# A change to a kernel

A Trainium2 kernel in raw Bass for eight cores. Each change is traced through the code before it is run; then its result is given, and at the end why.

## The inputs

From the reference program:

~~~python
kernel_name = 'mk_xattn_ffn_d1_seqx_r4_f18d63'
~~~

The reference program's inputs, by name, type and shape, before any split over the cores:

~~~text
x: float32 [32, 112, 256]
ctx_1024: float32 [32, 375, 256]
L0_xattn_ln_l_w: float32 [256]
L0_xattn_ln_l_b: float32 [256]
L0_xattn_ln_c_w: float32 [256]
L0_xattn_ln_c_b: float32 [256]
L0_xattn_Wq: float32 [256, 1024]
L0_xattn_Wkv: float32 [256, 2048]
L0_xattn_Wo: float32 [1024, 256]
L0_xattn_bo: float32 [256]
L0_ffn_w1_w: float32 [1024, 256]
L0_ffn_w1_s: float32 [1024]
L0_ffn_w2_w: float32 [1024, 256]
L0_ffn_w2_s: float32 [1024]
L0_ffn_h1_w: float32 [1024, 1024]
L0_ffn_h1_s: float32 [1024]
L0_ffn_h2_w: float32 [1024, 1024]
L0_ffn_h2_s: float32 [1024]
L0_ffn_w3_w: float32 [256, 1024]
L0_ffn_w3_s: float32 [256]
~~~

## The kernel

This version passes the check below. Parts that the changes do not touch are left out, as marked.

~~~python
from contextlib import ExitStack
import numpy as np
import concourse.bass as bass
from concourse import mybir
ALU = mybir.AluOpType
ACT = mybir.ActivationFunctionType
F32 = mybir.dt.float32
F32R = mybir.dt.float32r
I32 = mybir.dt.int32
U16 = mybir.dt.uint16
CORES = 8
B, NQ, DIM = 32, 112, 256
E = B // CORES
SK, H, D = 375, 16, 64
INNER = H * D
HID = 1024
P = 128
KC = DIM // P
SC, SP_ = 3, SK // 3
SKE = SK + 1
PAIRS = H // 2
QUADS = H // 4
# ... lines 23 to 26 left out
CLIP = 11.0
MAGIC = 1597463007.0
NEWTON = 3
ROWS = E * NQ
EARLY_ROWS = (E - 1) * NQ
HC = HID // P
# ... lines 33 to 36 left out
LOOK = 1024
# ... lines 38 to 44 left out
def units_of_iteration(e):
# ... lines 46 to 48 left out
    for j in range(QUADS):
        units += [("K", e + 1, 2 * j), ("K", e + 1, 2 * j + 1)]
        if j:
            units.append(("O", e, j - 1))
        if j == 1:
            units += [("V", e + 1) + hc for hc in V_LOW]
        if e == E - 2 and 2 <= j < E:
            units.append(("T", j - 2))
    units += [("V", e + 1, 1, 0), ("V", e + 1, 1, 1)]
    if e == E - 2:
        units.append(("Z", 0))
    units += [("O", e, 3), ("V", e + 1, 1, 2)]
    if e < E - 2:
        units += [("X", e + 2, k) for k in range(KC)]
    return units + [("W", e)]
PROLOGUE = ([("X", 0, k) for k in range(KC)] + [("K", 0, m) for m in range(PAIRS)]
            + [("V", 0) + hc for hc in V_LOW + V_HIGH[:1]] + [("L", k) for k in range(KC)]
            + [("V", 0) + hc for hc in V_HIGH[1:]] + [("Q", m) for m in range(PAIRS)] + [("X", 1, k) for k in range(KC)])
FF_UNITS = ([(g, m) for m in range(HC) for g in "GH"] + [("M", m) for m in range(HC - 1)] + [("Z", 1)]
            + [("M", HC - 1)] + [("N", m) for m in range(HC)] + [("F", r) for r in range(E)])
ORDER = PROLOGUE + [u for e in range(E) for u in units_of_iteration(e)] + FF_UNITS
PLACE = {u: n for n, u in enumerate(ORDER)}
assert len(PLACE) == len(ORDER)
# ... lines 72 to 84 stand in the diff
    v, h, t = work[0], work[1], work[2]
    eps, minus_half, one_half_more = const[0], const[1], const[2]
    pool_ops = nc.gpsimd
    pool_ops.tensor_tensor(v, var, eps, ALU.add).then_inc(newton, 1)
    pool.wait_ge(newton, first + 1)
    pool_ops.tensor_tensor(h, v, minus_half, ALU.mult).then_inc(newton, 1)
    pool_ops.tensor_scalar(out.bitcast(I32), v.bitcast(I32), -0.5, MAGIC, ALU.mult, ALU.add).then_inc(newton, 1)
    for k in range(NEWTON):
# ... lines 93 to 100 left out
        last = k == NEWTON - 1
        pool_ops.tensor_tensor(out, out, t, ALU.mult).then_inc(done if last else newton, 1)
NEWTON_OPS = 3 + 4 * NEWTON - 1
def inverse_root_on_vector(nc, dve, out, var, work, newton, first, done):
# ... lines 105 to 109 left out
    for k in range(NEWTON):
# ... lines 111 to 116 left out
        last = k == NEWTON - 1
        nc.vector.scalar_tensor_tensor(out=out, in0=t, scalar=1.5, in1=out, op0=ALU.add, op1=ALU.mult
                                       ).then_inc(done if last else newton, 1)
VECTOR_OPS = 3 + 3 * NEWTON - 1
def inverse_root_of_column(nc, dve, out, var, work, newton, first, done):
# ... lines 122 to 126 left out
    for k in range(NEWTON):
# ... lines 128 to 131 left out
        last = k == NEWTON - 1
        nc.vector.scalar_tensor_tensor(out=out, in0=t, scalar=1.5, in1=out, op0=ALU.add, op1=ALU.mult
                                       ).then_inc(done if last else newton, 1)
COLUMN_OPS = 3 + 2 * NEWTON - 1
def program(nc, io, out):
    ff_copy = nc.dram_tensor("ff_copy", [P, FF_COLS], F32, kind="Internal").ap()
    with ExitStack() as ctx:
# ... lines 139 to 141 left out
        place = {"next": base}
        def size(shape):
            return 4 * int(np.prod(shape[1:]))
        def sb(name, shape, dt=F32):
            at = place["next"]
            place["next"] = at + (size(shape) + 31) // 32 * 32
            assert place["next"] <= base + 53000 * 4, (name, place["next"] - base)
            return nc.alloc_sbuf_tensor_at(name, shape, dt, offset=at)
        def over(start, *tensors):
            at, made = start, []
            for name, shape, dt in tensors:
                made.append(nc.alloc_sbuf_tensor_at(name, shape, dt, offset=at))
                at += (size(shape) + 31) // 32 * 32
            return made, at
        def sem(name):
            return ctx.enter_context(nc.semaphore(name))
        wkv_at = place["next"]
        wkv_hi = sb("wkv_hi", [P, KC, 2 * INNER], F32R)
        wkv_lo = sb("wkv_lo", [P, KC, 2 * INNER], F32R)
        wo_hi = sb("wo_hi", [P, PAIRS, DIM], F32R)
        wo_lo = sb("wo_lo", [P, PAIRS, DIM], F32R)
        ctx_at = place["next"]
        ctx_in = sb("ctx_in", [SP_, SC, DIM])
        ctx_n = sb("ctx_n", [SP_, SC, DIM])
        ctx_f = sb("ctx_f", [P, KC, SK])
        ctx_end = place["next"]
# ... lines 168 to 177 stand in the diff
        v_at = place["next"]
        v = sb("v", [SP_, SC, H, D1])
        probs_at = place["next"]
        probs = sb("probs", [SP_, 2, SC, 4 * NQ])
        o = sb("o", [NQ, 2, 4 * D])
        oT_hi = sb("oT_hi", [P, PAIRS, NQ], F32R)
        oT_lo = sb("oT_lo", [P, PAIRS, NQ], F32R)
        v_end = place["next"]
# ... lines 186 to 191 left out
        ff_scales = s1, s2, t1, t2 = [sb(name, [P, HC]) for name in FF_SCALES]
        stats = sb("stats", [P, SC, 6])
        mv = sb("mv", [P, SC, 2])
        rstd = sb("rstd", [P, SC, 1])
# ... lines 196 to 231 left out
        def early_part(name, chunks):
            first = W_FIRST[name]
            return early[:, first:first + W_COLS[name]].rearrange("p (k n) -> p k n", k=chunks)
        w1, w2, h1 = early_part("w1", KC), early_part("w2", KC), early_part("h1", HC)
        banks = ctx.enter_context(nc.psum_tensor("banks", [P, 8, 512], F32))
        scores, mixed = banks[:, SCORES:MIXED, :], banks[:, MIXED:, :]
        kv_in = [sem("kv_in%d" % n) for n in range(KV_PARTS)]
        wo_in, wq_in, bo_in, s3_in = sem("wo_in"), sem("wq_in"), sem("bo_in"), sem("s3_in")
        lnc_in, lnl_in = sem("lnc_in"), sem("lnl_in")
        scales_in, scaled = sem("scales_in"), sem("scaled")
        heads = [sem("head%d" % n) for n in range(KV_PARTS)]
        tails = [sem("tail%d" % n) for n in range(KV_PARTS)]
        wq_head, wq_cut = sem("wq_head"), sem("wq_cut")
        wo_head, wo_cut = sem("wo_head"), sem("wo_cut")
        set_up, ident_set, zeros_set = sem("set_up"), sem("ident_set"), sem("zeros_set")
        ctx0_loaded = [sem("ctx0_loaded%d" % c) for c in range(SC)]
        ctx_loaded, x_loaded = sem("ctx_loaded"), sem("x_loaded")
        stats_done, mv_ready, rstd_ready, ctx_normed = sem("stats_done"), sem("mv_ready"), sem("rstd_ready"), sem("ctx_normed")
        x_stats_done, x_mv_ready, x_rstd_ready = sem("x_stats_done"), sem("x_mv_ready"), sem("x_rstd_ready")
        x_normed1, x_normed2, x_biased = sem("x_normed1"), sem("x_normed2"), sem("x_biased")
        newton, column_newton, vector_newton = sem("newton"), sem("column_newton"), sem("vector_newton")
# ... lines 253 to 259 stand in the diff
            "x1_ready", "x1_stats", "x1_mv", "x1_rstd", "x1_normed"))
        ff_copied, early_in, h2_in, w3_in = sem("ff_copied"), sem("early_in"), sem("h2_in"), sem("w3_in")
        looked, low_ready, inexact_set = sem("looked"), sem("low_ready"), sem("inexact_set")
        gated_heads, hidden_heads, hidden_ready = sem("gated_heads"), sem("hidden_heads"), sem("hidden_ready")
        scaled_rows, summed, stored = sem("scaled_rows"), sem("summed"), sem("stored")
        emptied = {"A": act_emptied, "D": dve_emptied, "Y": x1_ready}
        def wait_ready(eng, unit):
            eng.wait_ge(unit_ready, PLACE[unit] + 1)
        def wait_emptied(eng, unit, engine):
            eng.wait_ge(emptied[engine], count(engine, unit))
        def bank(unit):
            if unit in WIDE:
                return banks[:, WIDE.index(unit) % 8, :]
            if unit in RING:
                return banks[:, RING.index(unit) % 3, :]
            if unit[0] == "O":
                return mixed[:, unit[2] % 2, 4 * D1:]
            if unit[0] == "W":
                return mixed[:, 0, :]
            return banks[:, FF_BANKS[FF_UNITS.index(unit) % 8], :]
        GATED, MIDDLE, LAST = 0, HC, 2 * HC
        with nc.Block() as block:
            @block.sync
            def _(sp):
                def load_ctx(e):
                    sp.wait_ge(ctx_normed, e * SC)
                    sp.dma_start(ctx_in[:], io["ctx"][e]).then_inc(ctx_loaded, 16)
                def load_kv(n):
                    w = slice(n * KV_COLS, (n + 1) * KV_COLS)
                    sp.dma_start(raw_kv[:, :, w], io["wkv"][:, :, w]).then_inc(kv_in[n], 16)
                def copy_ff(first, end):
                    sp.dma_start(ff_copy[:, first:end], io["ff"][:, first:end]).then_inc(ff_copied, 16)
                for c in range(SC):
                    sp.dma_start(ctx_in[:, c, :], io["ctx"][0, :, c, :]).then_inc(ctx0_loaded[c], 16)
                load_kv(0)
                for t, name in ((lnc_w, "lnc_w"), (lnc_b, "lnc_b")):
                    sp.dma_start(t[:], io[name]).then_inc(lnc_in, 16)
                sp.dma_start(x[:], io["x"].rearrange("e n d -> n e d")).then_inc(x_loaded, 16)
# ... lines 298 to 300 left out
                sp.dma_start(raw_q[:], io["wq"]).then_inc(wq_in, 16)
                load_ctx(1)
                sp.dma_start(raw_o[:], io["wo"]).then_inc(wo_in, 16)
                sp.dma_start(bo_rows[:], io["bo"].partition_broadcast(P)).then_inc(bo_in, 16)
                sp.dma_start(s3_rows[:], io["s3"].partition_broadcast(P)).then_inc(s3_in, 16)
                for t, name in zip(ff_scales, FF_SCALES):
                    sp.dma_start(t[:], io[name]).then_inc(scales_in, 16)
# ... lines 308 to 310 left out
                for n in range(KV_PARTS):
                    sp.wait_ge(tails[n], 1)
                sp.wait_ge(wo_cut, 1)
                wait_ready(sp, ("Q", PAIRS - 1))
                sp.wait_ge(ff_copied, 32)
                sp.dma_start(early[:], ff_copy[:, 0:EARLY]).then_inc(early_in, 16)
                load_ctx(3)
                sp.wait_ge(early_in, 16)
                copy_ff(EARLY, FF_COLS)
                sp.wait_ge(ff_copied, 48)
# ... lines 321 to 327 stand in the diff
                roots_done = {"n": 0}
                def roots(out, mean_var, n, ready, at_least, done):
                    pool.wait_ge(ready, at_least)
                    inverse_root(nc, pool, out[:], mean_var[:, :, 1:2], [const[:, 0:n, k:k + 1] for k in range(3)],
                                 [work[:, 0:n, k:k + 1] for k in range(3)], newton, NEWTON_OPS * roots_done["n"], done)
# ... lines 333 to 352 stand in the diff
                    nc.gpsimd.tensor_tensor(wkv_lo[:, :, w], raw_kv[:, :, w], wkv_hi[:, :, w], ALU.subtract
                                            ).then_inc(tails[n], 1)
                nc.gpsimd.memset(ident[:], 0.0).then_inc(ident_set, 1)
                pool.wait_ge(ident_set, 1)
                nc.gpsimd.affine_select(out=ident[:], in_=ident[:], compare_op=ALU.not_equal, fill=1.0,
                                        base=0, pattern=[[-1, P]], channel_multiplier=1).then_inc(ident_set, 1)
                for k, c in enumerate((EPS, -0.5, 1.5)):
                    nc.gpsimd.memset(const[:, :, k:k + 1], c).then_inc(set_up, 1)
# ... lines 361 to 370 stand in the diff
                tail(2)
                roots(x_rstd2, x_mv2, E, x_mv_ready, 2 * E, x_rstd_ready)
                pool.wait_ge(wq_head, 1)
# ... lines 374 to 393 stand in the diff
                    for _ in range(n):
                        nc.tensor.matmul(mixed[:, 1, 0:P], ident[:], ident[:], start=True, stop=True)
                def open_unit(unit):
                    before = None
                    if unit in WIDE:
                        if WIDE.index(unit) >= 8:
                            before = WIDE[WIDE.index(unit) - 8]
                    elif RING.index(unit) >= 3:
                        before = RING[RING.index(unit) - 3]
                    else:
                        before = [u for n, u in enumerate(WIDE) if n % 8 == RING.index(unit)][-1]
                    if before is not None:
                        wait_emptied(pe, before, readers(before)[-1])
                    return bank(unit)
                def in_three(out, terms, start=True, stop=True):
                    passes = [(a, b) for sh, sl, mh, ml in terms for a, b in ((sh, mh), (sh, ml), (sl, mh))]
                    for n, (a, b) in enumerate(passes):
                        last = nc.tensor.matmul(out, a, b, start=start and n == 0, stop=stop and n == len(passes) - 1)
                    return last
                def transpose_ctx(e):
                    for k in range(KC):
                        ps = open_unit(("X", e, k))
                        if k == 0:
                            pe.wait_ge(ctx_normed, SC * (e + 1))
                        for c in range(SC):
                            last = nc.tensor.transpose(ps[:, c * SP_:(c + 1) * SP_], ctx_n[:, c, k * P:(k + 1) * P],
                                                       ident[0:SP_, 0:SP_])
                        last.then_inc(unit_ready, 1)
                def transpose_latents():
                    for k in range(KC):
                        ps = open_unit(("L", k))
                        pe.wait_ge(x_normed2, E)
                        for e in range(E):
                            last = nc.tensor.transpose(ps[:, e * NQ:(e + 1) * NQ], x_n2[:, e, k * P:(k + 1) * P],
                                                       ident[0:NQ, 0:NQ])
                        last.then_inc(unit_ready, 1)
                def project_k(e, pairs):
                    spaces = [open_unit(("K", e, m)) for m in pairs]
                    for k in range(KC):
                        if 0 in pairs:
                            wait_emptied(pe, ("X", e, k), "D")
                        for m, ps in zip(pairs, spaces):
                            w = slice(m * P, (m + 1) * P)
                            last = in_three(ps[:, 0:SKE], [(wkv_hi[:, k, w], wkv_lo[:, k, w], ctxT_hi[:, k, :], ctxT_lo[:, k, :])],
                                            start=k == 0, stop=k == KC - 1)
                            if k == KC - 1:
                                last.then_inc(unit_ready, 1)
                def project_v(e, half, c):
                    w = slice(INNER + half * 512, INNER + (half + 1) * 512)
                    ps = open_unit(("V", e, half, c))
                    s = slice(c * SP_, (c + 1) * SP_)
                    in_three(ps[0:SP_, :], [(ctxT_hi[:, k, s], ctxT_lo[:, k, s], wkv_hi[:, k, w], wkv_lo[:, k, w])
                                            for k in range(KC)]).then_inc(unit_ready, 1)
                def project_q(m):
                    ps = open_unit(("Q", m))
                    w = slice(m * P, (m + 1) * P)
                    for k in range(KC):
                        if m == 0:
                            pe.wait_ge(x_split, k + 1)
                        last = in_three(ps[:, 0:ROWS], [(wq_hi[:, k, w], wq_lo[:, k, w], xT_hi[:, k, :], xT_lo[:, k, :])],
# ... lines 454 to 473 stand in the diff
                            wait_emptied(pe, ("V", e) + hc, readers(("V", e) + hc))
                    if j >= 2:
                        wait_emptied(pe, ("O", e, j - 2), "D")
                    elif e:
                        if j == 1:
                            wait_emptied(pe, ("O", e - 1, 3), "D")
                        else:
                            wait_emptied(pe, ("W", e - 1), "Y")
                    pe.wait_ge(clipped, 12 * e + 3 * j + SC)
                    for h in range(4):
                        if h == 2 and between is not None:
                            transpose_o(e, between)
                        for c in range(SC):
                            last = nc.tensor.matmul(mixed[0:NQ, j % 2, h * D1:(h + 1) * D1],
                                                    probs[:, j % 2, c, h * NQ:(h + 1) * NQ], v[:, c, 4 * j + h, :],
                                                    start=c == 0, stop=c == SC - 1)
                    last.then_inc(mixed_ready, 1)
                def transpose_o(e, j):
                    ps = bank(("O", e, j))
                    pe.wait_ge(o_normed, QUADS * e + j + 1)
                    for n in range(2):
                        last = nc.tensor.transpose(ps[:, n * NQ:(n + 1) * NQ], o[:, j % 2, n * P:(n + 1) * P],
                                                   ident[0:NQ, 0:NQ])
                    last.then_inc(unit_ready, 1)
                def project_o(e, pairs):
                    ps = bank(("W", e))
                    wait_emptied(pe, ("O", e, max(QUADS - 2, pairs[-1] // 2)), "D")
                    last = in_three(ps[0:NQ, 0:DIM], [(oT_hi[:, m, :], oT_lo[:, m, :], wo_hi[:, m, :], wo_lo[:, m, :])
                                                      for m in pairs], start=0 in pairs, stop=PAIRS - 1 in pairs)
                    if PAIRS - 1 in pairs:
                        last.then_inc(unit_ready, 1)
                def transpose_rows(e):
                    ps = open_unit(("T", e))
                    pe.wait_ge(x1_normed, e + 1)
                    for k in range(KC):
                        last = nc.tensor.transpose(ps[:, k * NQ:(k + 1) * NQ], x1_n[:, e, k * P:(k + 1) * P],
                                                   ident[0:NQ, 0:NQ])
                    last.then_inc(unit_ready, 1)
                def sum_low_bits(i):
                    ps = open_unit(("Z", i)) if i == 0 else open_ff(("Z", i))
                    pe.wait_ge(low_ready, i + 1)
                    nc.tensor.matmul(ps[0:1, 0:1], low_seen[:, i:i + 1], ones[:], start=True, stop=True).then_inc(unit_ready, 1)
                def open_ff(unit):
                    n = FF_UNITS.index(unit)
                    if n in (0, 1, 7):
                        before = RING[-1 if n == 7 else n - 3]
                        wait_emptied(pe, before, readers(before)[-1])
                    elif n < 5:
                        pe.wait_ge(exp_done, 12 * E)
                    elif n == 5:
                        wait_emptied(pe, ("O", E - 1, 3), "D")
                    elif n == 6:
                        wait_emptied(pe, ("W", E - 1), "Y")
                    else:
                        before = FF_UNITS[n - 8]
                        wait_emptied(pe, before, readers(before))
                    return bank(unit)
                def iteration(e):
                    for j in range(QUADS):
# ... lines 533 to 564 left out
                def last_attention_and_first_products(exact):
# ... lines 566 to 591 left out
                    before, now = slice(0, EARLY_ROWS), slice(EARLY_ROWS, ROWS)
# ... lines 593 to 596 left out
                    wait_emptied(pe, ("T", e), "A")
                    for u in gates[0:2]:
                        gate_unit(u, now, (0,))
                    wait_emptied(pe, ("T", e), "D")
                    for n, u in enumerate(gates):
# ... lines 602 to 605 left out
                        else:
                            gate_unit(u, slice(0, ROWS)).then_inc(unit_ready, 1)
                    hidden("M", h1, act_a, GATED, w_of, x_of)
                def hidden(name, w, part, ready, w_of, x_of):
                    for ms in [(0, 1)] + [(m,) for m in range(2, HC)]:
# ... lines 611 to 613 left out
                        for k in range(HC):
                            if ms[0] == 0:
                                pe.wait_ge(hidden_ready, ready + k + 1)
# ... lines 617 to 620 left out
                def last_products(exact):
# ... lines 622 to 633 left out
                    pe.wait_ge(hidden_ready, LAST + HC)
                    for r in range(E):
                        for k in range(HC // 2, HC):
                            last = down(r, k)
                        last.then_inc(unit_ready, 1)
# ... lines 639 to 642 left out
                pe.wait_ge(zeros_set, 2)
# ... lines 644 to 647 left out
                for n, hc in enumerate(V_LOW + V_HIGH):
                    if n % SC == 0:
                        pe.wait_ge(tails[2 + n // SC], 1)
                    project_v(0, *hc)
                    if n == SC:
                        transpose_latents()
                pe.wait_ge(wq_cut, 1)
# ... lines 655 to 661 stand in the diff
                low = pe.value_load(inexact[0:1, 0:1])
                with pe.If(low > 0):
                    last_attention_and_first_products(exact=False)
                with pe.Else():
# ... lines 666 to 675 left out
            def _(act):
                def empty_ctx(e):
                    for k in range(KC):
                        wait_ready(act, ("X", e, k))
                        nc.scalar.activation(ctx_f[:, k, :], bank(("X", e, k))[:, 0:SK], ACT.Identity,
# ... lines 681 to 687 stand in the diff
                        wait_ready(act, u)
                        nc.scalar.copy(v[:, c, 8 * half:8 * half + 8, 0:D],
                                       bank(u)[0:SP_, :].rearrange("p (h d) -> p h d", d=D)).then_inc(act_emptied, 1)
                def empty_o(e, j):
                    wait_ready(act, ("O", e, j))
                    nc.scalar.copy(oT_hi[:, 2 * j:2 * j + 2, :],
# ... lines 694 to 701 stand in the diff
                    wait_ready(act, ("T", e))
                    nc.scalar.copy(f_hi[:, :, e * NQ:(e + 1) * NQ],
                                   bank(("T", e))[:, 0:KC * NQ].rearrange("p (k n) -> p k n", n=NQ)).then_inc(act_emptied, 1)
                def head(n):
                    act.wait_ge(kv_in[n], 16)
                    w = slice(n * KV_COLS, (n + 1) * KV_COLS)
                    nc.scalar.copy(wkv_hi[:, :, w], raw_kv[:, :, w]).then_inc(heads[n], 1)
                act.wait_ge(exp_loaded, 1)
                nc.scalar.activation(idle[:], idle[:], ACT.Exp).then_inc(exp_loaded, 1)
# ... lines 711 to 713 left out
                head(0)
                act.wait_ge(lnc_in, 32)
                empty_ctx(0)
                head(1)
                head(2)
                act.wait_ge(lnl_in, 32)
                nc.scalar.mul(lnl_w[:], lnl_w[:], float(D) ** -0.5).then_inc(scaled, 1)
                nc.scalar.mul(lnl_b[:], lnl_b[:], float(D) ** -0.5).then_inc(scaled, 1)
                for m in range(PAIRS):
# ... lines 723 to 725 left out
                    if m == 5:
                        act.wait_ge(wq_in, 16)
                        nc.scalar.copy(wq_hi[:], raw_q[:]).then_inc(wq_head, 1)
                for n, hc in enumerate(V_LOW + V_HIGH):
                    empty_v(("V", 0) + hc)
                    if n == SC:
                        act.wait_ge(scaled, 2)
                        for k in range(KC):
                            wait_ready(act, ("L", k))
                            nc.scalar.activation(xT_f[:, k, :], bank(("L", k))[:, 0:ROWS], ACT.Identity,
                                                 scale=lnl_w[:, k:k + 1], bias=lnl_b[:, k:k + 1]).then_inc(act_emptied, 1)
                for m in range(PAIRS):
                    wait_ready(act, ("Q", m))
                    nc.scalar.copy(q_full[:, m, :], bank(("Q", m))[:, 0:ROWS]).then_inc(act_emptied, 1)
                    if m == 2:
                        act.wait_ge(wo_in, 16)
                        nc.scalar.copy(wo_hi[:], raw_o[:]).then_inc(wo_head, 1)
# ... lines 743 to 770 left out
                def silu(m):
                    wait_ready(act, ("G", m))
                    if m >= 2:
                        wait_emptied(act, ("H", m - 2), "D")
                    nc.scalar.activation(gate[:, m % 2, :], bank(("G", m))[:, 0:ROWS], ACT.Silu,
                                         scale=s1[:, m:m + 1]).then_inc(act_emptied, 1)
                def gated_head(m):
                    wait_emptied(act, ("H", m), "D")
                    nc.scalar.copy(a_hi[:, m, :], full[:, m % 2, :]).then_inc(gated_heads, 1)
# ... lines 780 to 785 left out
                for name, s, stage in (("M", t1, MIDDLE), ("N", t2, LAST)):
                    for m in range(HC):
                        wait_ready(act, (name, m))
                        act.wait_ge(hidden_ready, stage + m - 1)
                        nc.scalar.activation(full[:, m % 2, :], bank((name, m))[:, 0:ROWS], ACT.Gelu,
                                             scale=s[:, m:m + 1]).then_inc(act_emptied, 1)
# ... lines 792 to 796 left out
            def _(dve):
                def ctx_stats(e):
                    if e:
                        dve.wait_ge(ctx_loaded, 16 * e)
                    for c in range(SC):
                        if e == 0:
                            dve.wait_ge(ctx0_loaded[c], 16)
                        nc.vector.bn_stats(stats[0:SP_, c, :], ctx_in[:, c, :]).then_inc(stats_done, 1)
                    dve.wait_ge(stats_done, SC * (e + 1))
                    for c in range(SC):
                        nc.vector.bn_aggr(mv[0:SP_, c, :], stats[0:SP_, c, :]).then_inc(mv_ready, 1)
                def normalise_ctx(e):
                    if e:
                        dve.wait_ge(rstd_ready, e)
                        wait_ready(dve, ("X", e - 1, KC - 1))
                    else:
                        dve.wait_ge(mv_ready, SC)
# ... lines 814 to 816 left out
                    for c in range(SC):
                        nc.vector.tensor_scalar(ctx_n[:, c, :], ctx_in[:, c, :], mv[0:SP_, c, 0:1], rstd[0:SP_, c, :],
                                                ALU.subtract, ALU.mult).then_inc(ctx_normed, 1)
                def split_ctx(e, chunks=range(KC)):
                    for k in chunks:
                        wait_emptied(dve, ("X", e, k), "A")
                        nc.vector.tensor_copy(ctxT_hi[:, k, 0:SK], ctx_f[:, k, :]).then_inc(head_done, 1)
                        dve.wait_ge(head_done, KC * e + k + 1)
                        nc.vector.tensor_tensor(ctxT_lo[:, k, 0:SK], ctx_f[:, k, :], ctxT_hi[:, k, 0:SK],
                                                ALU.subtract).then_inc(dve_emptied, 1)
# ... lines 827 to 831 left out
                    for e in range(E):
                        nc.vector.bn_aggr(mean_var[0:NQ, e, :], x_stats[0:NQ, e, :]).then_inc(x_mv_ready, 1)
                def normalise_latents(out, source, turn, mean_var, root, done):
                    dve.wait_ge(x_rstd_ready, turn + 1)
# ... lines 836 to 846 stand in the diff
                        wait_ready(dve, u)
                        nc.vector.tensor_copy(v[:, c, 8 * half:8 * half + 8, 0:D],
                                              bank(u)[0:SP_, :].rearrange("p (h d) -> p h d", d=D)
                                              ).then_inc(dve_emptied, 1)
                def tail_o(e, j):
                    u = ("O", e, j)
                    wait_emptied(dve, u, "A")
                    ps = bank(u)[:, 0:2 * NQ].rearrange("p (m n) -> p m n", n=NQ)
# ... lines 855 to 862 stand in the diff
                    n = QUADS * e + j + 1
                    dve.wait_ge(mixed_ready, n)
                    ps = mixed[0:NQ, j % 2, 0:4 * D1].rearrange("p (h d) -> p h d", d=D1)
                    nc.vector.reciprocal(rden[:, j % 2], ps[:, :, D:D1]).then_inc(rden_ready, 1)
                    dve.wait_ge(rden_ready, n)
                    nc.vector.tensor_tensor(o[:, j % 2, :].rearrange("p (h d) -> p h d", d=D),
                                            ps[:, :, 0:D], rden[:, j % 2].to_broadcast([NQ, 4, D]), ALU.mult
                                            ).then_inc(o_normed, 1)
                def finish(e):
                    wait_ready(dve, ("W", e))
                    if e == 0:
                        dve.wait_ge(x_biased, E)
                    nc.vector.tensor_tensor(x[:, e, :], bank(("W", e))[0:NQ, 0:DIM], x[:, e, :], ALU.add).then_inc(x1_ready, 1)
                def normalise_rows(e):
# ... lines 877 to 884 left out
                    nc.vector.tensor_scalar(x1_n[:, e, :], x[:, e, :], x_mv[0:NQ, 0, 0:1], x_rstd[0:NQ, 0, :],
                                            ALU.subtract, ALU.mult).then_inc(x1_normed, 1)
                def tail_rows(e):
                    wait_emptied(dve, ("T", e), "A")
                    s = slice(e * NQ, (e + 1) * NQ)
                    nc.vector.tensor_tensor(f_lo[:, :, s], bank(("T", e))[:, 0:KC * NQ].rearrange("p (k n) -> p k n", n=NQ),
                                            f_hi[:, :, s], ALU.subtract).then_inc(dve_emptied, 1)
                def look(n, weights):
                    half = weights.bitcast(U16).rearrange("p (n w) -> p n w", w=2)[:, :, 0]
                    nc.vector.tensor_reduce(low_parts[:, n:n + 1], half, mybir.AxisListType.X, ALU.max).then_inc(looked, 1)
# ... lines 895 to 898 left out
                def look_late(n):
# ... lines 900 to 902 left out
                    if n < HC:
                        part = h2_tile[:, n, :]
                    else:
                        rows = LOOK // DIM
                        part = w3_tile[:, (n - HC) * rows:(n - HC + 1) * rows, :].rearrange("p k n -> p (k n)")
# ... lines 908 to 913 left out
                def set_inexact(i):
                    wait_ready(dve, ("Z", i))
                    nc.vector.tensor_copy(inexact[0:1, i:i + 1], bank(("Z", i))[0:1, 0:1]).then_inc(dve_emptied, 1)
                    wait_emptied(dve, ("Z", i), "D")
                    nc.vector.memset(idle[:], 0.0).then_inc(inexact_set, 1)
                def tail(n):
                    dve.wait_ge(heads[n], 1)
                    w = slice(n * KV_COLS, (n + 1) * KV_COLS)
                    nc.vector.tensor_tensor(wkv_lo[:, :, w], raw_kv[:, :, w], wkv_hi[:, :, w], ALU.subtract
# ... lines 923 to 929 left out
                normalise_ctx(0)
                dve.wait_ge(x_loaded, 16)
                latent_stats(x)
                split_ctx(0, range(1))
# ... lines 934 to 947 stand in the diff
                ctx_stats(1)
                empty_v(("V", 0, 1, 0))
                for k in range(KC):
                    wait_emptied(dve, ("L", k), "A")
                    nc.vector.tensor_copy(xT_hi[:, k, :], xT_f[:, k, :]).then_inc(x_head, 1)
                    dve.wait_ge(x_head, k + 1)
                    nc.vector.tensor_tensor(xT_lo[:, k, :], xT_f[:, k, :], xT_hi[:, k, :], ALU.subtract).then_inc(x_split, 1)
                normalise_ctx(1)
                dve.wait_ge(wo_head, 1)
                nc.vector.tensor_tensor(wo_lo[:], raw_o[:], wo_hi[:], ALU.subtract).then_inc(wo_cut, 1)
                split_ctx(1)
# ... lines 959 to 966 stand in the diff
                            if j == 0:
                                ctx_stats(e + 2)
                            if j == 1:
                                normalise_ctx(e + 2)
# ... lines 971 to 1013 left out
                def gated(m):
                    wait_ready(dve, ("H", m))
                    wait_emptied(dve, ("G", m), "A")
                    if m >= 2:
                        dve.wait_ge(hidden_ready, GATED + m - 1)
                    nc.vector.scalar_tensor_tensor(out=full[:, m % 2, :], in0=bank(("H", m))[:, 0:ROWS], scalar=s2[:, m:m + 1],
                                                   in1=gate[:, m % 2, :], op0=ALU.mult, op1=ALU.mult).then_inc(dve_emptied, 1)
# ... lines 1021 to 1032 left out
                for name, dst, stage in (("M", act_b, 0), ("N", act_a, 1)):
                    for m in range(HC):
                        wait_emptied(dve, (name, m), "A")
                        nc.vector.tensor_copy(dst[0][:, m, :], full[:, m % 2, :]).then_inc(hidden_heads, 1)
                        dve.wait_ge(hidden_heads, HC * stage + m + 1)
# ... lines 1038 to 1047 left out
                for r in range(E):
                    wait_ready(dve, ("F", r))
                    nc.vector.tensor_tensor(y[:, r, :], bank(("F", r))[0:NQ, 0:DIM], s3_rows[0:NQ, :], ALU.mult
                                            ).then_inc(dve_emptied, 1)
                    wait_emptied(dve, ("F", r), "D")
# ... lines 1053 to 1082 left out
~~~

## The check

Each version is built for the chip and then run in the instruction-level simulator with its race detector on. The run must end, and the outputs must be finite and agree with the reference within bounds. A version can fail by a data race, a semaphore race, a deadlock, NaN or inf, wrong values, a read of memory that it has not written, or a refusal by the build. The simulator fills memory that was never written with NaN and refuses most reads of bytes that still belong to an earlier tile.

## Change 1, to the kernel above

~~~diff
--- before.py
+++ after.py
@@ -72,13 +72,14 @@
 def readers(unit):
     if unit[0] == "V":
         return "D" if unit[2:] in ((0, 1), (1, 0)) else "A"
-    return {"X": "AD", "L": "A", "Q": "A", "K": "AD", "O": "AD", "W": "Y", "T": "AD", "Z": "D",
+    return {"X": "AD", "L": "A", "Q": "A", "K": "A", "O": "AD", "W": "Y", "T": "AD", "Z": "D",
             "G": "A", "H": "D", "M": "A", "N": "A", "F": "D"}[unit[0]]
 def count(engine, unit):
     return sum(engine in readers(u) for u in ORDER[:PLACE[unit] + 1])
 WIDE = PROLOGUE[:PROLOGUE.index(("Q", 0))]
 RING = [u for u in ORDER if (u[0] in "XLQKVT" or u == ("Z", 0)) and u not in WIDE]
 SCORES, MIXED = 3, 6
+FINISHED = (0, 2, 1)
 FF_BANKS = ([(len(RING) - 3) % 3, (len(RING) - 2) % 3, SCORES, SCORES + 1, SCORES + 2, MIXED + 1, MIXED, (len(RING) - 1) % 3])
 assert sorted(FF_BANKS) == list(range(8))
 def inverse_root(nc, pool, out, var, const, work, newton, first, done):
@@ -168,10 +169,8 @@
         ctxT_hi = sb("ctxT_hi", [P, KC, SKE], F32R)
         ctxT_lo = sb("ctxT_lo", [P, KC, SKE], F32R)
         k_at = place["next"]
-        k_hi = sb("k_hi", [P, PAIRS, SK], F32R)
-        k_lo = sb("k_lo", [P, PAIRS, SK], F32R)
-        q_hi = sb("q_hi", [P, PAIRS, 2 * NQ], F32R)
-        q_lo = sb("q_lo", [P, PAIRS, 2 * NQ], F32R)
+        keys = sb("keys", [P, PAIRS, SK])
+        place["next"] = max(place["next"], k_at + 4 * ROWS * (2 * HC + 4))
         k_end = place["next"]
         q_full_at = place["next"]
         q_full = sb("q_full", [P, PAIRS, ROWS])
@@ -253,7 +252,6 @@
         ctx0_rstd, exp_loaded = sem("ctx0_rstd"), sem("exp_loaded")
         unit_ready, act_emptied, dve_emptied = sem("unit_ready"), sem("act_emptied"), sem("dve_emptied")
         head_done, x_head, x_split = sem("head_done"), sem("x_head"), sem("x_split")
-        q_heads, q_ready = sem("q_heads"), sem("q_ready")
         scores_ready, exp_done, clipped = sem("scores_ready"), sem("exp_done"), sem("clipped")
         mixed_ready, rden_ready, o_normed = sem("mixed_ready"), sem("rden_ready"), sem("o_normed")
         x1_ready, x1_stats, x1_mv, x1_rstd, x1_normed = (sem(n) for n in (
@@ -321,7 +319,7 @@
                 wait_ready(sp, ("V", E - 1, 1, SC - 1))
                 sp.dma_start(h2_tile[:], ff_copy[:, W_FIRST["h2"]:W_FIRST["w3"]].rearrange("p (k n) -> p k n", k=HC)
                              ).then_inc(h2_in, 16)
-                sp.wait_ge(q_ready, 2 * E * QUADS)
+                sp.wait_ge(scores_ready, SC * E * QUADS)
                 sp.dma_start(w3_tile[:], ff_copy[:, W_FIRST["w3"]:].rearrange("p (k n) -> p k n", k=HC)).then_inc(w3_in, 16)
             @block.gpsimd
             def _(pool):
@@ -333,20 +331,6 @@
                     roots_done["n"] += 1
                 def ctx_roots(e):
                     roots(rstd, mv, SC, mv_ready, SC * (e + 1), rstd_ready)
-                def split_q(e, j):
-                    if e:
-                        pool.wait_ge(scores_ready, 12 * (e - 1) + SC * (j + 1))
-                    else:
-                        wait_emptied(pool, ("Q", 2 * j + 1), "A")
-                    m = slice(2 * j, 2 * j + 2)
-                    parts = [(slice(h * D, (h + 1) * D), m, slice(h * NQ, (h + 1) * NQ)) for h in range(2)]
-                    for n, s in enumerate(parts):
-                        nc.gpsimd.tensor_copy(q_hi[s], q_full[s[0], m, e * NQ:(e + 1) * NQ]).then_inc(q_heads, 1)
-                        pool.wait_ge(q_heads, 2 * (QUADS * e + j) + n + 1)
-                    for n, s in enumerate(parts):
-                        nc.gpsimd.tensor_tensor(q_lo[s], q_full[s[0], m, e * NQ:(e + 1) * NQ], q_hi[s], ALU.subtract
-                                                ).then_inc(q_ready, 1)
-                        pool.wait_ge(q_ready, 2 * (QUADS * e + j) + n + 1)
                 def tail(n):
                     pool.wait_ge(heads[n], 1)
                     w = slice(n * KV_COLS, (n + 1) * KV_COLS)
@@ -361,10 +345,8 @@
                 for t in (ctxT_hi, ctxT_lo):
                     nc.gpsimd.memset(t[:, :, SK:SKE].bitcast(F32), 0.0).then_inc(zeros_set, 1)
                 nc.gpsimd.memset(ones[:], 1.0).then_inc(set_up, 1)
-                for t in (q_hi, q_lo):
-                    nc.gpsimd.memset(t[:].bitcast(F32), 0.0).then_inc(zeros_set, 1)
                 nc.gpsimd.memset(v[:, :, :, D:D1], 1.0).then_inc(zeros_set, 1)
-                pool.wait_ge(zeros_set, 5)
+                pool.wait_ge(zeros_set, 3)
                 tail(0)
                 pool.wait_ge(set_up, 4 + 3)
                 roots(x_rstd, x_mv, E, x_mv_ready, E, x_rstd_ready)
@@ -374,20 +356,13 @@
                 nc.gpsimd.tensor_tensor(wq_lo[:], raw_q[:], wq_hi[:], ALU.subtract).then_inc(wq_cut, 1)
                 ctx_roots(1)
                 pool.wait_ge(rstd_ready, 1)
-                for j in range(QUADS):
-                    split_q(0, j)
                 ctx_roots(2)
                 pool.wait_ge(bo_in, 16)
                 pool.wait_ge(x_normed1, E)
                 for e in range(E):
                     nc.gpsimd.tensor_tensor(x[:, e, :], x[:, e, :], bo_rows[0:NQ, :], ALU.add).then_inc(x_biased, 1)
                 pool.wait_ge(x_biased, E)
-                for e in range(E - 1):
-                    for j in range(QUADS):
-                        split_q(e + 1, j)
-                        if j == 0 and 0 < e < E - 2:
-                            ctx_roots(e + 2)
-                            pool.wait_ge(rstd_ready, e + 2)
+                ctx_roots(3)
             @block.tensor
             def _(pe):
                 def warm(n):
@@ -454,20 +429,28 @@
                                         start=k == 0, stop=k == KC - 1)
                     last.then_inc(unit_ready, 1)
                 def qk(e, j):
-                    pe.wait_ge(q_ready, 2 * (QUADS * e + j + 1))
-                    wait_emptied(pe, ("K", e, 2 * j + 1), "D")
+                    for m in (2 * j, 2 * j + 1):
+                        wait_emptied(pe, ("Q", m), "A")
+                        wait_emptied(pe, ("K", e, m), "A")
                     if e == 0 and j == 0:
                         wait_emptied(pe, ("V", 0, 1, 0), "D")
                         wait_emptied(pe, ("V", 0, 1, SC - 1), "A")
-                    for c in range(SC):
-                        if e or j:
-                            pe.wait_ge(exp_done, 12 * e + 3 * j + c - 3 + 1)
-                        s = slice(c * SP_, (c + 1) * SP_)
-                        for n in range(2):
-                            m = 2 * j + n
-                            last = in_three(scores[0:SP_, c, n * 2 * NQ:(n + 1) * 2 * NQ],
-                                            [(k_hi[:, m, s], k_lo[:, m, s], q_hi[:, m, :], q_lo[:, m, :])])
-                        last.then_inc(scores_ready, 1)
+                    def head(n, h, c):
+                        rows = slice(h * D, (h + 1) * D)
+                        return nc.tensor.matmul(scores[0:SP_, c, (2 * n + h) * NQ:(2 * n + h + 1) * NQ],
+                                                keys[rows, 2 * j + n, c * SP_:(c + 1) * SP_],
+                                                q_full[rows, 2 * j + n, e * NQ:(e + 1) * NQ], start=True, stop=True)
+                    if e or j:
+                        pe.wait_ge(exp_done, 12 * e + 3 * j)
+                    for i in range(2 * SC):
+                        n = i // SC
+                        upper = head(n, 0, i % SC)
+                        lower = head(n, 1, (i + 2) % SC)
+                        if i == 4:
+                            lower.then_inc(scores_ready, 1)
+                        if i == 5:
+                            upper.then_inc(scores_ready, 1)
+                            lower.then_inc(scores_ready, 1)
                 def pv(e, j, between=None):
                     if j == 0 or j == 2:
                         for hc in V_LOW[1:] if j == 0 else (V_HIGH[0], V_HIGH[2]):
@@ -655,7 +638,7 @@
                 for m in range(PAIRS):
                     project_q(m)
                 transpose_ctx(1)
-                pe.wait_ge(zeros_set, 5)
+                pe.wait_ge(zeros_set, 3)
                 for e in range(E - 1):
                     iteration(e)
                 pe.wait_ge(inexact_set, 1)
@@ -681,7 +664,7 @@
                                              scale=lnc_w[:, k:k + 1], bias=lnc_b[:, k:k + 1]).then_inc(act_emptied, 1)
                 def empty_k(e, m):
                     wait_ready(act, ("K", e, m))
-                    nc.scalar.copy(k_hi[:, m, :], bank(("K", e, m))[:, 0:SK]).then_inc(act_emptied, 1)
+                    nc.scalar.copy(keys[:, m, :], bank(("K", e, m))[:, 0:SK]).then_inc(act_emptied, 1)
                 def empty_v(u):
                     half, c = u[2:]
                     if readers(u) == "A":
@@ -694,8 +677,8 @@
                                    bank(("O", e, j))[:, 0:2 * NQ].rearrange("p (m n) -> p m n", n=NQ)
                                    ).then_inc(act_emptied, 1)
                 def exps(e, j):
-                    for c in range(SC):
-                        act.wait_ge(scores_ready, 12 * e + 3 * j + c + 1)
+                    for n, c in enumerate(FINISHED):
+                        act.wait_ge(scores_ready, 12 * e + 3 * j + n + 1)
                         nc.scalar.activation(probs[:, j % 2, c, :], scores[0:SP_, c, 0:4 * NQ], ACT.Exp
                                              ).then_inc(exp_done, 1)
                 def empty_rows(e):
@@ -836,11 +819,6 @@
                     for e in range(E):
                         nc.vector.tensor_scalar(out[:, e, :], source[:, e, :], mean_var[0:NQ, e, 0:1], root[0:NQ, e, :],
                                                 ALU.subtract, ALU.mult).then_inc(done, 1)
-                def tail_k(e, m):
-                    u = ("K", e, m)
-                    wait_emptied(dve, u, "A")
-                    nc.vector.tensor_tensor(k_lo[:, m, :], bank(u)[:, 0:SK], k_hi[:, m, :], ALU.subtract
-                                            ).then_inc(dve_emptied, 1)
                 def empty_v(u):
                     half, c = u[2:]
                     if readers(u) == "D":
@@ -855,8 +833,8 @@
                     nc.vector.tensor_tensor(oT_lo[:, 2 * j:2 * j + 2, :], ps, oT_hi[:, 2 * j:2 * j + 2, :],
                                             ALU.subtract).then_inc(dve_emptied, 1)
                 def clip(e, j):
-                    for c in range(SC):
-                        dve.wait_ge(exp_done, 12 * e + 3 * j + c + 1)
+                    for n, c in enumerate(FINISHED):
+                        dve.wait_ge(exp_done, 12 * e + 3 * j + n + 1)
                         nc.vector.tensor_scalar(probs[:, j % 2, c, :], probs[:, j % 2, c, :], float(np.exp(-CLIP)),
                                                 float(np.exp(CLIP)), ALU.max, ALU.min).then_inc(clipped, 1)
                 def norm_o(e, j):
@@ -934,14 +912,10 @@
                 latent_means(0, x_mv)
                 split_ctx(0, range(1, KC))
                 tail(1)
-                for m in range(2):
-                    tail_k(0, m)
                 normalise_latents(x_n1, x, 0, x_mv, x_rstd, x_normed1)
                 dve.wait_ge(x_normed1, E)
                 latent_stats(x_n1)
                 latent_means(1, x_mv2)
-                for m in range(2, PAIRS):
-                    tail_k(0, m)
                 tail(3)
                 empty_v(("V", 0, 0, 1))
                 normalise_latents(x_n2, x_n1, 1, x_mv2, x_rstd2, x_normed2)
@@ -959,8 +933,6 @@
                 for e in range(E - 1):
                     for j in range(QUADS):
                         clip(e, j)
-                        tail_k(e + 1, 2 * j)
-                        tail_k(e + 1, 2 * j + 1)
                         if j:
                             tail_o(e, j - 1)
                         if e + 2 < E:
~~~

### Trace

1. The diff in order.
   - `readers("K")` goes from "AD" to "A"; `FINISHED = (0, 2, 1)` is new.
   - `k_hi`, `k_lo`, `q_hi`, `q_lo` become `keys` [128, 8, 375] F32, with a floor on `place["next"]`.
   - Semaphores `q_heads` and `q_ready` go.
   - The `w3_tile` DMA waits for `scores_ready` 48.
   - Pool loses `split_q` and two memsets, `zeros_set` totals 3, and `ctx_roots(3)` moves.
   - `qk` uses 64-row fp32 matmuls over score banks 3, 4, 5.
   - `exps` and `clip` follow `FINISHED`; `empty_k` writes `keys`; DVE loses `tail_k`.

2. Space. The old block held 2·8·375·4 + 2·8·224·4 = 24000 + 14336 = 38336 bytes. The new floor is 4·448·20 = 35840 bytes, above the 12000 of `keys`. Total use drops by 2496 bytes. The overlays on `k_at` are left out; the floor has the size of twenty ROWS-wide rows, which would hold two 8-chunk activations plus `full[2]` and `gate[2]`.

3. Counts. `count("D", ...)` no longer includes K and DVE no longer increments for K, so both sides drop together. `open_unit` waits on `readers(before)[-1]`, now "A" for K, and ACT is the only reader of that bank. The remaining DVE evacuations keep their relative order. No printed line still asks for K under "D".

4. Coverage of `qk`. For i = 0..5, `upper` uses bank i%3 and `lower` uses (i+2)%3:
   - i=0: upper 0, lower 2 (n=0). i=1: upper 1, lower 0. i=2: upper 2, lower 1.
   - i=3: upper 0, lower 2 (n=1). i=4: upper 1, lower 0. i=5: upper 2, lower 1.

   Bank 0 receives its four column blocks at i=0, 1, 3, 4 and is complete at `lower` of i=4, the first increment. Bank 2 has lower at 0, 3 and upper at 2, 5: complete at `upper` of i=5, the second. Bank 1 has upper at 1, 4 and lower at 2, 5: complete with the third. The order is 0, 2, 1, exactly `FINISHED`. The Trainium skill's TensorE page states that matmuls complete in program order even across tiles, so each increment covers the earlier writes.

5. Do two row tiles write one bank at once? The PSUM page of the Trainium skill makes that an error. Neighbours are banks 0,2,1,0,2,1,0,2,1,0,2,1, so adjacent instructions never share a bank. The nearest same-bank pair is `upper` of i=0 and `lower` of i=1, three issues apart. `lower` of i=1 needs rows 64–127, occupied by `lower` of i=0, which ends no earlier than `upper` of i=0. The other way, `lower` of i=0 and `upper` of i=2 both use bank 2, and `upper` of i=2 follows `upper` of i=1 on rows 0–63. That one ends after `lower` of i=0. The rotation separates them, though without a semaphore; a checker demanding one would object.

6. Does ACT collide with PE? After the first increment ACT reads bank 0 while i=5 writes banks 2 and 1. After the second it reads bank 2 while bank 1 is written. For the next group, `pe.wait_ge(exp_done, 12 * e + 3 * j)` requires all earlier exps: (0,1) waits 3, (1,0) waits 12, (3,3) waits 45. The old c=2 wait was also 12e+3j, so the largest requirement per group is unchanged.

7. Operands. Stationary is [64, 125], moving [64, 112], both F32 in SBUF, starting at partition 0 or 64; output is 125 partitions by 112 columns at 0, 112, 224, 336, inside one bank. `start=True` on each clears bits only, and nothing accumulates, so no partial sum is lost. The zero half of `q_hi` was needed for a 128-row product; here `rows` picks one head on both operands. Full fp32 replaces the three-term product, so precision should not fall.

8. RAW on new names. `keys` is written by `empty_k`, and `wait_emptied(pe, ("K", e, m), "A")` covers both pairs. `q_full` comes from ACT with `act_emptied`, and both Q units are waited for. All 375 columns and 448 rows are written.

9. WAR on `keys`. `empty_k(e+1, 2j)` overwrites pair 2j. The ACT loop is left out; ORDER places K(e+1, 2j) with group j. If it follows `exps(e, j)`, the last wait there, 12e+3j+3, is the last read of `keys` for both pairs. This has the same reach as the old c=2 wait for `k_hi`.

10. Later use of `q_full`. Pool once finished reading it after `scores_ready` 36; now PE reads it until group (3,3). The `w3_tile` DMA formerly waited for the last Pool read and now waits for 3·4·4 = 48, the last PE read. Could the later load deadlock DVE in `look_late`? Z(1) stands after M(6), well after attention, but the placement of the w3 looks is left out. The chunks with n ≥ HC are the last ones. No printed line places one before a `clip(3, j)`.

11. Pool. `ctx_roots(3)` now follows `x_biased` directly. Are `work` and `rstd` free? It first waits for `mv_ready` 12. DVE reaches that in `ctx_stats(3)` at e=1, after `normalise_ctx(2)`, which waited for `rstd_ready` 2. So the preceding root has completed, and its DVE reader was issued earlier on the in-order DVE queue. The trailing `rstd_ready` wait had no later Pool user. `ctx_roots(2)` is still preceded by the `rstd_ready` 1 wait. The order of roots is kept, so the `newton` thresholds hold.

12. `zeros_set`: two `ctxT` memsets plus one for `v` give 3; Pool and PE wait for 3, and the early PE wait of 2 stays reachable.

13. Waits lost with `tail_k`. In the prologue DVE no longer waits for K(0, m). PE still waits for X(0, k) on "D" before projecting, and `split_ctx(1)` waits for X(1, k) on ACT, which PE issues after V(0) and Q. In iterations, `split_ctx(e+2)` depends on X(e+2), after the V(e+1) reads of `ctxT` in ORDER. `clip` still waits for each exp in ACT's order, and `pv` waits for all three clips at 12e+3j+3.

14. Weighing. No certain fault appears. The riskiest access is the pair of row tiles sharing score banks three issues apart, closed by `lower = head(n, 1, (i + 2) % SC)` with in-order matmul completion. The next risk is the late `w3_tile` load against unseen overlays and looks, closed for `q_full` by `sp.wait_ge(scores_ready, SC * E * QUADS)`. The version is expected to pass; if it fails, a bank race is likeliest.

Verdict before the run: it passes the check (chance of passing: 77 in 100).

### Result

The version failed with a data race.

~~~text
PsumBankConflict: PSUM bank conflict (core 0): PE WRITE(banks) and the earlier PE WRITE(banks) both use PSUM bank 3, partitions 0-31, and nothing orders them: the earlier instruction is PE instruction #178 and engine PE is only synchronized with PE instructions through #165. PSUM collision: two Tensor Engine matmuls from different row tiles (stationary operands at SBUF partitions 0 and 64, tiling mode 64x128) write the same PSUM bank quadrant (partitions 0-124 and 0-124) without ordering. The PE array runs different row tiles of one tiling mode concurrently; on trn2 this is NRT error 1004 (PSUM_COLLISION) at 4 or more fp32 columns per matmul and silently wrong sums at 1-2 columns.
Prior Instruction I-555 :  PE Matmult wait:S[act_emptied]>=16 out=[dt.float32@banks_set+1536:[[4096, 125], [1, 112]]] in=[dt.float32@q_full_59_set:[[3584, 64], [1, 112]], dt.float32@keys_58_set:[[3000, 64], [1, 125]]] start_tensor_calc=True stop_tensor_calc=True tile_size=(64, 128) tile_position=(0, 0) 
Current Instruction I-558 :  PE Matmult out=[dt.float32@banks_set+1648:[[4096, 125], [1, 112]]] in=[dt.float32@q_full_59_set+229376:[[3584, 64], [1, 112]], dt.float32@keys_58_set+192000:[[3000, 64], [1, 125]]] start_tensor_calc=True stop_tensor_calc=True tile_size=(64, 128) tile_position=(64, 0) 
~~~

## Trying a fix

Step 5 found this pair: I-555 is `upper` of i=0, I-558 is `lower` of i=1, both in bank 3. Issue order alone separates them. Each turn of the rotation must wait for the completion of the previous `upper`, which also covers the `lower` before it.

~~~diff
--- before.py
+++ after.py
@@ -253,4 +253,5 @@
         unit_ready, act_emptied, dve_emptied = sem("unit_ready"), sem("act_emptied"), sem("dve_emptied")
         head_done, x_head, x_split = sem("head_done"), sem("x_head"), sem("x_split")
+        upper_done = sem("upper_done")
         scores_ready, exp_done, clipped = sem("scores_ready"), sem("exp_done"), sem("clipped")
         mixed_ready, rden_ready, o_normed = sem("mixed_ready"), sem("rden_ready"), sem("o_normed")
@@ -445,5 +446,9 @@
                     for i in range(2 * SC):
                         n = i // SC
+                        if i:
+                            pe.wait_ge(upper_done, (2 * SC - 1) * (QUADS * e + j) + i)
                         upper = head(n, 0, i % SC)
+                        if i < 2 * SC - 1:
+                            upper.then_inc(upper_done, 1)
                         lower = head(n, 1, (i + 2) % SC)
                         if i == 4:
~~~

Before turn i, `upper` of i-1 and everything PE issued ahead of it are complete, which covers both same-bank partners; only `lower` of i-1 may overlap, in another bank. Each group adds five increments, and `upper` of i=5 keeps its single one on `scores_ready`. Between groups `exp_done` orders the banks. The count follows e and j, so both arms agree. The main risk is a second fault in left-out lines, such as an overlay on `q_full` or the `w3_tile` wait. Chance of passing: 76 in 100.

The patched version passed the check.

The pass confirms that a wait for the previous `upper` orders both same-bank pairs of each turn; the patched version was not run on a chip. It cures the fault and keeps `keys`, the 64-row products and the bank order. It gives up starting `upper` of turn i before `upper` of turn i-1 completes, though for its own bank it needs only `lower` of turn i-2. The forecast's risk in left-out lines did not show.

## Why change 1 failed

The PSUM page of the Trainium skill decides the case: different row tiles may not write one bank at the same time, and software must order them. Before the change, the 128-row product with zero halves in `q_hi` and `q_lo` kept the scores off separate row tiles. The page measured the error at four or more columns; whether writes three issues apart overlap was not run, so harm on a chip stays unclear.

The trace in hindsight. Step 5 found the exact pair and then dismissed it: "The rotation separates them, though without a semaphore". It took the occupation of rows 64–127 by `lower` of i=0 as a delay past the end of the PSUM writes of `upper` of i=0. In-order completion permits overlap. Its argument for bank 2 fails in the same way: following `upper` of i=1 on rows 0–63 does not make `upper` of i=2 start only after that matmul has completed, because back-to-back matmuls overlap.

Step 14 called the three-issue distance plus in-order completion a closing line, which it is not; that order does support the `scores_ready` increments of step 4. Step 7 rightly saw that the zero half had served the 128-row product, but missed that this full-height product had also kept the scores off row tiles. The bank order of step 4 recounts correctly, and the patched version keeps it.

To carry over. When matmuls are cut to fewer rows and so run in different row tiles, as here at partitions 0 and 64, list the row tile and tiling mode of every writer of each PSUM bank and 32-partition quadrant; writes from two row tiles of one tiling mode to the same one need a real wait or an explicit drain between them, or separate banks, and neither issue distance nor in-order completion supplies that order.
